# A change to a kernel

A Trainium2 kernel in Tile for eight cores. Each change is traced through the code before it is run; then its result is given, and at the end why.

## The inputs

From the reference program:

~~~python
kernel_name = 'mk_seq_preln_d1_jaxref_r4_123956'
~~~

The reference program's inputs, by name, type and shape, before any split over the cores:

~~~text
L0_attn_hidden_states: bfloat16 [2, 2048, 256]
L0_attn_Wq: bfloat16 [256, 256]
L0_attn_bq: bfloat16 [256]
L0_attn_Wqa: bfloat16 [256, 16]
L0_attn_bqa: bfloat16 [16]
L0_attn_Wk: bfloat16 [256, 256]
L0_attn_bk: bfloat16 [256]
L0_attn_Wka: bfloat16 [256, 16]
L0_attn_bka: bfloat16 [16]
L0_attn_Wt: bfloat16 [256, 256]
L0_attn_bt: bfloat16 [256]
L0_ffn_norm_weight: bfloat16 [256]
L0_ffn_router_w: bfloat16 [8, 256]
L0_ffn_sw1: bfloat16 [256, 1024]
L0_ffn_sb1: bfloat16 [1024]
L0_ffn_sw2: bfloat16 [1024, 256]
L0_ffn_sb2: bfloat16 [256]
L0_ffn_ew1: bfloat16 [8, 256, 1024]
L0_ffn_eb1: bfloat16 [8, 1024]
L0_ffn_ew2: bfloat16 [8, 1024, 256]
L0_ffn_eb2: bfloat16 [8, 256]
~~~

## The kernel

This version passes the check below. Parts that the changes do not touch are left out, as marked.

~~~python
from contextlib import ExitStack
from concourse import mybir
from concourse.replica_groups import get_cc_xor_peer_info
import concourse.bass as bass
bf = mybir.dt.bfloat16
f32 = mybir.dt.float32
i16 = mybir.dt.int16
i32 = mybir.dt.int32
u32 = mybir.dt.uint32
ALU = mybir.AluOpType
ACT = mybir.ActivationFunctionType
AX = mybir.AxisListType
ENG = mybir.EngineType
def input_shard_spec():
    return {"L0_attn_hidden_states": ("core_a", ("core_b", "hbm"), None)}
def kernel(tc, ins, outs):
    nc = tc.nc
    out = outs[0]
    G = [list(range(8))]
    V, S, P, T = nc.vector, nc.scalar, nc.gpsimd, nc.tensor
    pid = V.partition_id()
    b4 = V.snap((pid // 4) * 4, min_val=0, max_val=4)
    x_in = ins["L0_attn_hidden_states"]
    def after(late, early):
        tc.add_manual_dep(late.ins, early.ins.name,
                          mybir.DependencyInfo(mybir.DependencyClass.Sync, mybir.DependencyReason.DATA), reason="pace")
    with ExitStack() as es:
        cp = es.enter_context(tc.sbuf_pool(name="const", bufs=1))
        wp = es.enter_context(tc.sbuf_pool(name="wts", bufs=1))
        sp = es.enter_context(tc.sbuf_pool(name="work", bufs=1))
        rp = es.enter_context(tc.sbuf_pool(name="rot", bufs=2))
# ... lines 32 to 34 left out
        psm = es.enter_context(tc.psum_pool(name="psm", bufs=2))
        es.enter_context(tc.manual_schedule(engines={ENG.PE, ENG.SP, ENG.DVE, ENG.Activation, ENG.Pool}))
        def mm(shape, dt=f32):
            return pmm.tile(shape, dt, name="mm", tag="mm")
        def sm(shape, dt=f32):
            return psm.tile(shape, dt, name="sm", tag="sm")
        def wt(name, shape):
            return wp.tile(shape, bf, name=name)
        bj = cp.tile([128, 9], f32, name="bj")
        V.memset(bj[:], 0.0)
        V.tensor_copy(bj[:, 8:9], bj[:, bass.ds(b4, 1)])
        kd = "(k p) n -> p k n"
        xb = sp.tile([128, 4, 256], bf, name="xb")
        xsrc = x_in[0].rearrange("(p a) d -> p a d", a=4)
        Wq, Wk, Wt_ = wt("Wq", [128, 2, 256]), wt("Wk", [128, 2, 256]), wt("Wt", [128, 2, 256])
        Wqa, Wka = wt("Wqa", [128, 2, 16]), wt("Wka", [128, 2, 16])
        nc.sync.dma_start(out=xb[:, 0:2], in_=xsrc[:, 0:2])
# ... lines 52 to 54 left out
        nc.sync.dma_start(out=Wk[:], in_=ins["L0_attn_Wk"][:, :].rearrange(kd, p=128))
        vecs = wt("vecs", [128, 4, 2])
        nc.sync.dma_start(out=Wka[:], in_=ins["L0_attn_Wka"][:, :].rearrange(kd, p=128))
        for i, n in enumerate(("L0_attn_bq", "L0_attn_bk", "L0_ffn_norm_weight", "L0_attn_bt")):
            nc.sync.dma_start(out=vecs[:, i], in_=ins[n][:].rearrange("(k p) -> p k", p=128))
        nc.sync.dma_start(out=Wt_[:], in_=ins["L0_attn_Wt"][:, :].rearrange(kd, p=128))
        rw, rows, sb2r = wt("rw", [8, 256]), wt("rows", [2, 256]), wt("sb2r", [1, 256])
        nc.sync.dma_start(out=rw[:], in_=ins["L0_ffn_router_w"][:, :])
        for i, n in enumerate(("L0_attn_bq", "L0_attn_bt")):
            nc.sync.dma_start(out=rows[i:i + 1, :], in_=ins[n][:].unsqueeze(0))
        nc.sync.dma_start(out=sb2r[:], in_=ins["L0_ffn_sb2"][:].unsqueeze(0))
        sb1, eb1, eb2 = wt("sb1", [128, 8]), wt("eb1", [128, 8, 8]), wt("eb2", [8, 256])
        sw1, sw2 = wt("sw1", [128, 2, 1024]), wt("sw2", [128, 8, 256])
        w2r = "(p m) n -> p m n"
        early = wp.tile([128, 4, 2048], bf, name="ew_early", tag="ew_early")
        ew1 = [early[:, 2 * e].rearrange("p (k n) -> p k n", k=2) for e in range(2)]
        ew2 = [early[:, 2 * e + 1].rearrange("p (m n) -> p m n", m=8) for e in range(2)]
        ew1 += [wt(f"ew1_{e}", [128, 2, 1024])[:] for e in range(2, 8)]
        ew2 += [wt(f"ew2_{e}", [128, 8, 256])[:] for e in range(2, 8)]
        def load_big(t, src, gate):
            after(nc.sync.dma_start(out=t, in_=src), gate)
        def load_expert(e, which, gate):
            if which == 1:
                load_big(ew1[e], ins["L0_ffn_ew1"][e].rearrange(kd, p=128), gate)
            else:
                load_big(ew2[e], ins["L0_ffn_ew2"][e].rearrange(w2r, m=8), gate)
        onesb = cp.tile([128, 128], bf, name="onesb")
        P.memset(onesb[:], 1.0)
        identb = cp.tile([128, 128], bf, name="identb")
        P.affine_select(out=identb[:], in_=onesb[:], compare_op=ALU.is_equal, fill=0.0, base=0,
                        pattern=[[-1, 128]], channel_multiplier=1)
        cneg = cp.tile([128, 256], bf, name="cneg")
        P.memset(cneg[:], -1.0 / 256.0)
        Cm = cp.tile([128, 2, 256], bf, name="Cm")
        P.affine_select(out=Cm[:], in_=cneg[:].unsqueeze(1).to_broadcast([128, 2, 256]), compare_op=ALU.not_equal,
                        fill=255.0 / 256.0, base=0, pattern=[[128, 2], [-1, 256]], channel_multiplier=1)
        expo = cp.tile([128, 4], f32, name="expo")
        P.memset(expo[:], -0.5)
        onesf = cp.tile([128, 128], f32, name="onesf")
        P.memset(onesf[:], 1.0)
        warm = cp.tile([128, 1], f32, name="warm")
        S.activation(warm[:], onesb[:, 0:1], ACT.Exp)
        st = sp.tile([128, 4, 6], f32, name="st")
        mv = sp.tile([128, 4, 2], f32, name="mv")
        rs1 = sp.tile([128, 4], f32, name="rs1")
        xT = sp.tile([128, 2, 512], bf, name="xT")
        def tr_w(W):
            pt = mm([128, 2, 256], bf)
            for ki in range(2):
                for ko in range(2):
                    T.transpose(pt[:, ko, ki * 128:(ki + 1) * 128], W[:, ki, ko * 128:(ko + 1) * 128], identb[:])
            return pt
        def center(W, transposed):
            pt = mm([128, 2, 256])
            for j in range(2):
                for k in range(2):
                    if transposed:
                        T.matmul(pt[:, j], lhsT=W[:, k, j * 128:(j + 1) * 128], rhs=Cm[:, k], start=(k == 0), stop=(k == 1))
                    else:
                        T.matmul(pt[:, j], lhsT=Cm[:, k, j * 128:(j + 1) * 128], rhs=W[:, k], start=(k == 0), stop=(k == 1))
            return pt
        def wtile(name):
            return wp.tile([128, 2, 256], bf, name=name)
        def proj(Wc, a, pt):
            for k in range(2):
                T.matmul(pt[:], lhsT=xT[:, k, a * 128:(a + 1) * 128], rhs=Wc[:, k], start=(k == 0), stop=(k == 1))
        def stats(a):
            V.bn_stats(out=st[:, a], in_=xb[:, a])
            V.bn_aggr(out=mv[:, a], in_=st[:, a])
        def xT_half(h):
            pt = mm([128, 2, 256], bf)
            for a in range(2):
                for k in range(2):
                    T.transpose(pt[:, k, a * 128:(a + 1) * 128], xb[:, 2 * h + a, k * 128:(k + 1) * 128], identb[:])
            return pt
        def warm_pe(n):
            pt = mm([128, 128])
            for _ in range(n):
                T.matmul(pt[:], lhsT=onesb[:], rhs=onesb[:], start=True, stop=True)
# ... lines 134 to 140 left out
        ve1 = sp.tile([128, 4], f32, name="ve1")
        def bn(a):
            V.bn_stats(out=st[:, a], in_=xb[:, a])
        def ag(a):
            V.bn_aggr(out=mv[:, a], in_=st[:, a])
# ... lines 146 to 153 left out
        V.tensor_scalar(out=ve1[:], in0=mv[:, :, 1], scalar1=1e-5, scalar2=None, op0=ALU.add)
        P.tensor_tensor(out=rs1[:], in0=ve1[:], in1=expo[:], op=ALU.pow)
        V.tensor_copy(xT[:, :, 256:512], p1[:])
        hm0 = cp.tile([128, 2, 16], f32, name="hm0")
        hm = cp.tile([128, 2, 16], f32, name="hm")
        P.affine_select(out=hm0[:], in_=onesf[:, :32].rearrange("p (k h) -> p k h", k=2), compare_op=ALU.is_ge, fill=0.0, base=0,
                        pattern=[[128, 2], [-16, 16]], channel_multiplier=1)
        P.affine_select(out=hm[:], in_=hm0[:], compare_op=ALU.is_ge, fill=0.0, base=15,
                        pattern=[[-128, 2], [16, 16]], channel_multiplier=-1)
# ... lines 163 to 167 left out
        Wqq = sp.tile([128, 2, 16], bf, name="Wqq")
        V.tensor_scalar(out=Wqq[:], in0=pf[:], scalar1=0.25, scalar2=None, op0=ALU.mult)
        pWqc = center(Wq, False)
        Wqc = wtile("Wqc")
        S.copy(Wqc[:], pWqc[:])
        triu = cp.tile([128, 128], bf, name="triu")
        P.affine_select(out=triu[:], in_=onesb[:], compare_op=ALU.is_gt, fill=0.0, base=0,
                        pattern=[[1, 128]], channel_multiplier=-1)
        iot = cp.tile([128, 1024], i16, name="iot")
        P.iota(iot[:], pattern=[[1, 1024]], base=0, channel_multiplier=0)
        io8 = cp.tile([128, 8, 8], f32, name="io8")
        P.iota(io8[:], pattern=[[0, 8], [1, 8]], base=0, channel_multiplier=0, allow_small_or_imprecise_dtypes=True)
        def score_mm(LT, W):
            ps = sm([128, 4, 16])
            for a in range(4):
                for k in range(2):
                    T.matmul(ps[:, a], lhsT=LT[:, k, a * 128:(a + 1) * 128], rhs=W[:, k], start=(k == 0), stop=(k == 1))
            return ps
        def b4h(ap):
            return ap.unsqueeze(1).to_broadcast([128, 4, 16])
        def soft_max(ps, tag, fill1, fill2, fill3):
            sc = sp.tile([128, 4, 16], f32, name="sc" + tag)
            V.tensor_tensor(out=sc[:], in0=ps[:], in1=rs1[:].unsqueeze(2).to_broadcast([128, 4, 16]), op=ALU.mult)
            m16 = sp.tile([128, 16], bf, name="m16" + tag)
            V.tensor_reduce(out=m16[:], in_=sc[:].rearrange("p a h -> p h a"), axis=AX.X, op=ALU.max)
            pT = sm([16, 128], bf)
            T.transpose(pT[:], m16[:], identb[:])
            fill1()
            nm = sp.tile([16, 1], f32, name="nm" + tag)
            V.tensor_reduce(out=nm[:], in_=pT[:], axis=AX.X, op=ALU.max, negate=True)
            mb = sp.tile([16, 128], bf, name="mb" + tag)
            V.tensor_scalar(out=mb[:], in0=onesb[:16, :], scalar1=nm[:], scalar2=None, op0=ALU.mult)
            pa = sm([128, 2, 3, 16])
            T.matmul(pa[:, :, 2], lhsT=mb[:], rhs=identb[:16, :16].unsqueeze(1).to_broadcast([16, 2, 16]), start=True, stop=True)
            fill2()
            d = sp.tile([128, 4, 16], f32, name="d" + tag)
            V.tensor_tensor(out=d[:], in0=sc[:], in1=b4h(pa[:, 0, 2]), op=ALU.add)
            E = sp.tile([128, 4, 16], bf, name="E" + tag)
            S.activation(E[:], d[:], ACT.Exp)
            fill3()
            return E, pa
        def pool_send(E, pa, tok, tag):
# ... lines 210 to 214 left out
            t = sp.tile([128, 2, 3, 16], f32, name="t" + tag)
            V.tensor_tensor(out=t[:], in0=pa[:], in1=hm[:].unsqueeze(2).to_broadcast([128, 2, 3, 16]), op=ALU.mult)
            pay = sp.tile([128, 6], f32, name="pay" + tag)
            V.tensor_reduce(out=pay[:], in_=t[:].rearrange("p k j h -> p (k j) h"), axis=AX.X, op=ALU.add)
            al = sp.tile([128, 8, 6], f32, name="al" + tag)
            with tc.collective(replica_groups=G, shared_outs=[al[:]], sems=1) as cc:
                (recv,) = cc.sems
                inc = cc.remote_dma_broadcast_einops(al[:], pay[:], remote_sem=recv, repeat="R p f -> S p R f")
                cc.wait_inc(recv, inc, acquire=[al[:]])
            return al
        def combine(al, tag, scale=None):
            my = al[:, bass.ds(b4, 4), :].rearrange("p r (k j) -> p r k j", k=2)
            M = sp.tile([128, 2], f32, name="M" + tag)
            first = V.tensor_reduce(out=M[:], in_=my[:, :, :, 2].rearrange("p r k -> p k r"), axis=AX.X, op=ALU.min)
            F = sp.tile([128, 4, 2], f32, name="F" + tag)
            V.tensor_tensor(out=F[:], in0=M[:].unsqueeze(1).to_broadcast([128, 4, 2]), in1=my[:, :, :, 2], op=ALU.subtract)
            F2 = sp.tile([128, 4, 2], f32, name="F2" + tag)
            S.activation(F2[:], F[:], ACT.Exp)
            W = sp.tile([128, 4, 2, 2], f32, name="W" + tag)
            V.tensor_tensor(out=W[:], in0=my[:, :, :, 0:2], in1=F2[:].unsqueeze(3).to_broadcast([128, 4, 2, 2]), op=ALU.mult)
            R = sp.tile([128, 2, 2], f32, name="R" + tag)
            V.tensor_reduce(out=R[:], in_=W[:].rearrange("p r k j -> p k j r"), axis=AX.X, op=ALU.add)
            pr = sp.tile([128, 2], f32, name="pr" + tag)
            ri = sp.tile([128, 2], f32, name="ri" + tag)
            V.reciprocal(ri[:], R[:, :, 1])
            num = R[:, :, 0]
            if scale is not None:
                u = sp.tile([128, 2], f32, name="u" + tag)
                V.tensor_tensor(out=u[:], in0=num, in1=scale[:], op=ALU.mult)
                num = u[:]
            pr = sp.tile([128, 2], f32, name="pr" + tag)
            V.tensor_tensor(out=pr[:], in0=num, in1=ri[:], op=ALU.mult)
            return pr, first
        Qt = sp.tile([128, 4, 256], bf, name="Qt")
        Kt = sp.tile([128, 4, 256], bf, name="Kt")
        Wkc = wtile("Wkc")
        def evac_tok(eng, dst, a, pt):
            if eng is S:
                S.activation(dst[:, a], pt[:], ACT.Copy, scale=rs1[:, a:a + 1])
            else:
                V.tensor_scalar(out=dst[:, a], in0=pt[:], scalar1=rs1[:, a:a + 1], scalar2=None, op0=ALU.mult)
        ps = score_mm(xT, Wqq)
        pWkc = center(Wk, False)
        S.copy(Wkc[:], pWkc[:])
        def tok_tile(Wc, dst, a, eng):
            pt = mm([128, 256])
            proj(Wc, a, pt)
            return lambda: evac_tok(eng, dst, a, pt)
        late = []
        def fq1():
            tok_tile(Wqc, Qt, 0, S)()
        def fq2():
            late.append(tok_tile(Wqc, Qt, 1, S))
            late.append(tok_tile(Wqc, Qt, 2, V))
            late.append(tok_tile(Wqc, Qt, 3, S))
        def fq3():
            for f in late:
                f()
        Eq, paq = soft_max(ps, "q", fq1, fq2, fq3)
        alq = pool_send(Eq, paq, Qt, "q")
        vecf = cp.tile([128, 4, 2], f32, name="vecf")
        V.tensor_copy(vecf[:], vecs[:])
        Wka25 = sp.tile([128, 2, 16], f32, name="Wka25")
        V.tensor_scalar(out=Wka25[:], in0=Wka[:], scalar1=0.25, scalar2=None, op0=ALU.mult)
        Wkab = sp.tile([128, 2, 16], f32, name="Wkab")
        V.tensor_tensor(out=Wkab[:], in0=Wka25[:], in1=vecf[:, 0].unsqueeze(2).to_broadcast([128, 2, 16]), op=ALU.mult)
        kT = sp.tile([128, 2, 512], bf, name="kT")
# ... lines 282 to 287 left out
        after(nc.sync.dma_start(out=sb1[:], in_=ins["L0_ffn_sb1"][:].rearrange("(p m) -> p m", m=8)), g1)
        after(nc.sync.dma_start(out=eb2[:], in_=ins["L0_ffn_eb2"][:, :]), g1)
        load_big(sw1[:], ins["L0_ffn_sw1"][:, :].rearrange(kd, p=128), g1)
        load_big(sw2[:], ins["L0_ffn_sw2"][:, :].rearrange(w2r, m=8), g1)
        Wa = sp.tile([128, 2, 16], bf, name="Wa")
# ... lines 293 to 296 left out
        qT = sp.tile([128, 2, 512], bf, name="qT")
        def q_transposed(k):
            pt = mm([128, 512], bf)
            for a in range(4):
                T.transpose(pt[:, a * 128:(a + 1) * 128], Qt[:, a, k * 128:(k + 1) * 128], identb[:])
            S.activation(qT[:, k], pt[:], ACT.Identity, bias=vecf[:, 0, k:k + 1])
        q_transposed(0)
        ps = score_mm(kT, Wa)
        pq = sp.tile([128, 2], f32, name="pq")
        V.tensor_tensor(out=pq[:], in0=pr1[:], in1=vecf[:, 0], op=ALU.add)
        bkq = sp.tile([128, 2], f32, name="bkq")
        x1p = [pacc.tile([128, 2, 256], f32, name=f"x1p{h}") for h in range(2)]
        def x1(a):
            return x1p[a // 2][:, a % 2]
        def acc_mm(a, lhsT, rhs, start=False, stop=False):
            T.matmul(x1(a), lhsT=lhsT, rhs=rhs, start=start, stop=stop, skip_group_check=True)
        q_transposed(1)
        def fk1():
            for a in (0, 1):
                acc_mm(a, identb[:], xb[:, a], start=(a % 2 == 0))
        def fk2():
            for a in (2, 3):
                acc_mm(a, identb[:], xb[:, a], start=(a % 2 == 0))
            acc_mm(0, identb[:], Qt[:, 0])
        def fk3():
            V.tensor_tensor(out=bkq[:], in0=pq[:], in1=vecf[:, 1], op=ALU.mult)
        Ek, pak = soft_max(ps, "k", fk1, fk2, fk3)
        alk = pool_send(Ek, pak, Kt, "k")
        sb1f = cp.tile([128, 8], f32, name="sb1f")
        P.tensor_copy(sb1f[:], sb1[:])
        eoS = []
        for i in range(2):
            t = sp.tile([128, 2, 512], bf, name=f"eoS{i}")
# ... lines 330 to 337 left out
        Rf = sp.tile([128, 2, 8], f32, name="Rf")
        V.tensor_tensor(out=Rf[:], in0=prw[:], in1=vecf[:, 2].unsqueeze(2).to_broadcast([128, 2, 8]), op=ALU.mult)
        def split(dst, src):
            V.tensor_copy(dst[:, :, 0:8], src)
            V.tensor_tensor(out=dst[:, :, 8:16], in0=src, in1=dst[:, :, 0:8], op=ALU.subtract)
        RH = sp.tile([128, 2, 16], bf, name="RH")
        split(RH, Rf[:])
        for a in range(4):
            if a:
                acc_mm(a, identb[:], Qt[:, a])
            acc_mm(a, onesb[0:2, :], rows[:])
        p = tr_w(Wq)
        def hl_mm(dst, l0, l1, W):
            for i, (k, o) in enumerate(((0, 0), (1, 0), (0, 8), (1, 8))):
                T.matmul(dst, lhsT=(l0, l1)[k], rhs=W[:, k, o:o + 8], start=(i == 0), stop=(i == 3))
        pwr = sm([128, 2, 8])
        for j in range(2):
            hl_mm(pwr[:, j], WtT[:, 0, j * 128:(j + 1) * 128], WtT[:, 1, j * 128:(j + 1) * 128], RH)
        warm_pe(8)
        def s48(name):
            return sp.tile([128, 4, 8], f32, name=name)
        def s4(name):
            return sp.tile([128, 4], f32, name=name)
        def bc(ap):
            return ap.unsqueeze(2).to_broadcast([128, 4, 8])
        def be(ap):
            return ap.unsqueeze(1).to_broadcast([128, 4, 8])
        pr2, g2 = combine(alk, "k", pq)
        S.copy(WqT[:], p[:])
        load_expert(0, 1, g2)
        after(nc.sync.dma_start(out=eb1[:], in_=ins["L0_ffn_eb1"][:, :].rearrange("e (p m) -> p e m", m=8)), g2)
# ... lines 369 to 372 left out
        pk = sp.tile([128, 2], f32, name="pk")
        V.tensor_tensor(out=pk[:], in0=pr2[:], in1=bkq[:], op=ALU.add)
        Wts = sp.tile([128, 2, 256], bf, name="Wts")
        for k in range(2):
            V.tensor_scalar(out=Wts[:, k], in0=Wt_[:, k], scalar1=pk[:, k:k + 1], scalar2=None, op0=ALU.mult)
        WtR = sp.tile([128, 2, 8], f32, name="WtR")
        V.tensor_copy(WtR[:], pwr[:])
        bqb = sp.tile([128, 2, 128], bf, name="bqb")
        btb = sp.tile([128, 2, 128], bf, name="btb")
# ... lines 382 to 384 left out
        RHm = sp.tile([128, 2, 8], f32, name="RHm")
        for k in range(2):
            V.scalar_tensor_tensor(out=RHm[:, k], in0=WtR[:, k], scalar=pk[:, k:k + 1], in1=Rf[:, k], op0=ALU.mult, op1=ALU.add)
        RM = sp.tile([128, 2, 16], bf, name="RM")
        def x1_tile(a):
            for k in range(2):
                acc_mm(a, qT[:, k, a * 128:(a + 1) * 128], Wts[:, k], stop=(k == 1))
        for a in range(4):
            x1_tile(a)
        st2 = sp.tile([128, 4, 6], f32, name="st2")
        mv2 = sp.tile([128, 4, 2], f32, name="mv2")
        fr, nb2, ve2 = s4("fr"), s4("nb2"), s4("ve2")
        hh = sp.tile([128, 4, 256], bf, name="hh")
        nT = sp.tile([128, 2, 512], bf, name="nT")
        def bn2(a):
            V.bn_stats(out=st2[:, a], in_=x1(a))
        def ag2(a):
            V.bn_aggr(out=mv2[:, a], in_=st2[:, a])
        def pow2(h):
            hs = slice(2 * h, 2 * h + 2)
            V.tensor_scalar(out=ve2[:, hs], in0=mv2[:, hs, 1], scalar1=1.0 + 1e-8, scalar2=1e-13, op0=ALU.mult, op1=ALU.add)
            P.tensor_tensor(out=fr[:, hs], in0=ve2[:, hs], in1=expo[:, hs], op=ALU.pow)
        def ln2_apply(h):
            hs = slice(2 * h, 2 * h + 2)
            V.scalar_tensor_tensor(out=nb2[:, hs], in0=mv2[:, hs, 0], scalar=-1.0, in1=fr[:, hs], op0=ALU.mult, op1=ALU.mult)
            a = 2 * h
            V.tensor_scalar(out=hh[:, a], in0=x1(a), scalar1=mv2[:, a, 0:1], scalar2=fr[:, a:a + 1],
                            op0=ALU.subtract, op1=ALU.mult)
            a = 2 * h + 1
            S.activation(hh[:, a], x1(a), ACT.Identity, scale=fr[:, a:a + 1], bias=nb2[:, a:a + 1])
            pt = mm([128, 2, 256], bf)
            for a in range(2):
                for k in range(2):
                    T.transpose(pt[:, k, a * 128:(a + 1) * 128], hh[:, 2 * h + a, k * 128:(k + 1) * 128], identb[:])
            return pt
        def ln2_evac(h, pt):
            V.tensor_scalar(out=nT[:, 0, h * 256:(h + 1) * 256], in0=pt[:, 0], scalar1=vecf[:, 2, 0:1], scalar2=None, op0=ALU.mult)
            S.activation(nT[:, 1, h * 256:(h + 1) * 256], pt[:, 1], ACT.Copy, scale=vecf[:, 2, 1:2])
        bn2(0)
        bn2(1)
        ag2(0)
        ag2(1)
        bn2(2)
        pow2(0)
        bn2(3)
        ag2(2)
        ag2(3)
        split(RM, RHm[:])
        pow2(1)
        pb = sm([128, 6, 8])
        for a in range(4):
            sl = slice(a * 128, (a + 1) * 128)
            hl_mm(pb[:, a], xT[:, 0, sl], xT[:, 1, sl], RH)
        hl_mm(pb[:, 4], onesb[:], onesb[:], RH)
        hl_mm(pb[:, 5], btb[:, 0], btb[:, 1], RH)
        pg_ = sm([128, 3, 8])
        for j in range(2):
            hl_mm(pg_[:, j], WqT[:, 0, j * 128:(j + 1) * 128], WqT[:, 1, j * 128:(j + 1) * 128], RM)
        hl_mm(pg_[:, 2], bqb[:, 0], bqb[:, 1], RM)
        GM = sp.tile([128, 2, 16], bf, name="GM")
        csb = sp.tile([128, 2, 8], f32, name="csb")
        base = s48("base")
        pt0 = ln2_apply(0)
        split(GM, pg_[:, 0:2])
        pt1 = ln2_apply(1)
        ln2_evac(0, pt0)
        V.tensor_copy(csb[:], pb[:, 4:6])
        V.tensor_tensor(out=base[:], in0=pb[:, 0:4], in1=be(csb[:, 1]), op=ALU.add)
        V.tensor_tensor(out=base[:], in0=base[:], in1=be(pg_[:, 2]), op=ALU.add)
        pl = sm([128, 5, 8])
        hl_mm(pl[:, 4], onesb[:], onesb[:], GM)
        for a in range(4):
            sl = slice(a * 128, (a + 1) * 128)
            hl_mm(pl[:, a], xT[:, 0, sl], xT[:, 1, sl], GM)
        ln2_evac(1, pt1)
        lg, lgm, lm2, cg = s48("lg"), s48("lgm"), s48("lm2"), sp.tile([128, 8], f32, name="cg")
        V.tensor_copy(cg[:], pl[:, 4])
        V.tensor_tensor(out=lm2[:], in0=be(csb[:, 0]), in1=bc(mv2[:, :, 0]), op=ALU.mult)
        V.tensor_tensor(out=lgm[:], in0=be(cg[:]), in1=bc(mv[:, :, 0]), op=ALU.mult)
        V.tensor_tensor(out=lm2[:], in0=base[:], in1=lm2[:], op=ALU.subtract)
        V.tensor_tensor(out=lg[:], in0=pl[:, 0:4], in1=lgm[:], op=ALU.subtract)
        V.tensor_tensor(out=lg[:], in0=lg[:], in1=bc(rs1[:]), op=ALU.mult)
        V.tensor_tensor(out=lg[:], in0=lg[:], in1=lm2[:], op=ALU.add)
        V.tensor_tensor(out=lg[:], in0=lg[:], in1=bc(fr[:]), op=ALU.mult)
        gsh = sp.tile([128, 8, 512], bf, name="gsh")
        def shared1(m, eng):
            ph = mm([128, 512])
            for k in range(2):
                T.matmul(ph[:], lhsT=sw1[:, k, m::8], rhs=nT[:, k], start=(k == 0), stop=(k == 1))
            if eng is S:
                S.activation(gsh[:, m], ph[:], ACT.Relu, bias=sb1f[:, m:m + 1])
            else:
                V.tensor_scalar(out=gsh[:, m], in0=ph[:], scalar1=sb1f[:, m:m + 1], scalar2=0.0, op0=ALU.add, op1=ALU.max)
        def shared2(a):
            for m in range(8):
                acc_mm(a, gsh[:, m, a * 128:(a + 1) * 128], sw2[:, m])
            acc_mm(a, onesb[0:1, :], sb2r[:])
        shared1(0, S)
        ex, pr = s48("ex"), s48("pr")
        S.activation(ex[:], lg[:], ACT.Exp, scale=-1.0)
        V.tensor_scalar(out=ex[:], in0=ex[:], scalar1=1.0, scalar2=None, op0=ALU.add)
        V.reciprocal(pr[:], ex[:])
        mx8 = s48("mx8")
        ix8 = sp.tile([128, 4, 8], u32, name="ix8")
        for a in range(4):
            V.max(out=mx8[:, a], in_=pr[:, a])
        for a in range(4):
            V.max_index(out=ix8[:, a], in_max=mx8[:, a], in_values=pr[:, a])
        ixf = sp.tile([128, 4, 2], f32, name="ixf")
        V.tensor_copy(ixf[:], ix8[:, :, 0:2])
        oh = sp.tile([128, 4, 2, 8], f32, name="oh")
        V.tensor_tensor(out=oh[:], in0=io8[:].rearrange("p (a t) e -> p a t e", a=4),
                        in1=ixf[:].unsqueeze(3).to_broadcast([128, 4, 2, 8]), op=ALU.is_equal)
        mask = sp.tile([128, 4, 8], bf, name="mask")
        V.tensor_tensor(out=mask[:], in0=oh[:, :, 0], in1=oh[:, :, 1], op=ALU.add)
        for m in range(1, 8):
            shared1(m, S)
        pe2 = sm([128, 2, 8], bf)
        for k in range(2):
            T.transpose(pe2[:, k], eb2[:, k * 128:(k + 1) * 128], identb[:8, :8])
        eb2T = sp.tile([128, 2, 8], f32, name="eb2T")
        prk = sm([128, 5, 8])
        for a in range(4):
            T.matmul(prk[:, 4], lhsT=onesb[:], rhs=mask[:, a], start=(a == 0), stop=(a == 3))
# ... lines 509 to 512 left out
        V.tensor_scalar(out=mb_[:], in0=mask[:], scalar1=1024.0, scalar2=-1024.0, op0=ALU.mult, op1=ALU.add)
        ci = sp.tile([1, 8], i32, name="ci")
        V.tensor_scalar(out=ci[:], in0=prk[0:1, 4], scalar1=1.0, scalar2=512.0, op0=ALU.max, op1=ALU.min)
        V.tensor_tensor(out=rk[:], in0=prk[:, 0:4], in1=mb_[:], op=ALU.add)
        cnt = sp.tile([128, 8], f32, name="cnt")
# ... lines 518 to 521 left out
        eb1f = cp.tile([128, 8, 8], f32, name="eb1f")
        P.tensor_copy(eb1f[:], eb1[:])
        shared2(0)
        inc_ = sp.tile([128, 8], f32, name="inc_")
        V.tensor_tensor_scan(out=inc_[:], data0=onesf[:, :8], data1=cnt[:], initial=0.0, op0=ALU.mult, op1=ALU.add)
        off = sp.tile([128, 8], f32, name="off")
        V.tensor_tensor(out=off[:], in0=inc_[:], in1=cnt[:], op=ALU.subtract)
        oi = sp.tile([1, 8], i32, name="oi")
# ... lines 530 to 534 left out
        for nm, eng in (("T", T), ("S", S), ("V", V)):
            sh[nm] = [eng.shape_register(e) for e in range(8)]
            for q in range(2):
                eng.move_shape(sh[nm][4 * q:4 * q + 4], [[(1, n_e[e])] for e in range(4 * q, 4 * q + 4)])
        def dyn(nm, e, ap):
            return ap.shape_from_register(sh[nm][e])
        xga = {}
        Pes = {}
        def build(e):
            Pe = rp.tile([128, 4, 512], bf, name="Pe")
            for a in range(4):
                V.tensor_scalar(out=dyn("V", e, Pe[:, a]), in0=dyn("V", e, iot[:, 0:512]), scalar1=rk[:, a, e:e + 1], scalar2=None, op0=ALU.is_equal)
            Pes[e] = Pe
        def gather(e):
            xga[e] = r4.tile([128, 2, 512], bf, name="xga")
            for k in range(2):
                pg = mm([128, 512])
                for a in range(4):
                    T.matmul(dyn("T", e, pg[:]), lhsT=hh[:, a, k * 128:(k + 1) * 128], rhs=dyn("T", e, Pes[e][:, a]), start=(a == 0), stop=(a == 3))
                S.activation(dyn("S", e, xga[e][:, k]), dyn("S", e, pg[:]), ACT.Copy, scale=vecf[:, 2, k:k + 1])
        build(0)
        shared2(1)
        gather(0)
        build(1)
        shared2(2)
        gather(1)
        _, o_e = nc.values_load_multi_w_load_instructions(oi[0:1, :], engines=[ENG.DVE], min_val=0, max_val=1024,
                                                          skip_runtime_bounds_check_because=why)
        V.tensor_tensor(out=rank[:], in0=rank[:], in1=be(off[:]), op=ALU.add)
        pos, wgt = [], []
        den = s4("den")
        V.tensor_tensor(out=den[:], in0=mx8[:, :, 0], in1=mx8[:, :, 1], op=ALU.add)
        V.tensor_scalar(out=den[:], in0=den[:], scalar1=1e-6, scalar2=None, op0=ALU.add)
# ... lines 568 to 577 left out
        Pw = sp.tile([128, 4, 1024], bf, name="Pw")
        Sm = sp.tile([128, 8, 512], bf, name="Sm")
        def onehots(a):
            t1 = r4.tile([128, 1024], bf, name="t1")
            t2 = r4.tile([128, 1024], bf, name="t2")
            V.tensor_scalar(out=t1[:], in0=iot[:], scalar1=pos[0][:, a:a + 1], scalar2=wgt[0][:, a:a + 1], op0=ALU.is_equal, op1=ALU.mult)
            V.tensor_scalar(out=t2[:], in0=iot[:], scalar1=pos[1][:, a:a + 1], scalar2=wgt[1][:, a:a + 1], op0=ALU.is_equal, op1=ALU.mult)
            P.tensor_tensor(out=Pw[:, a], in0=t1[:], in1=t2[:], op=ALU.add)
        def sm_block(j, copy):
            pt = mm([128, 512], bf)
            for a in range(4):
                T.transpose(pt[:, a * 128:(a + 1) * 128], Pw[:, a, j * 128:(j + 1) * 128], identb[:])
            copy(Sm[:, j], pt[:])
        eoT = sp.tile([128, 2, 1536], bf, name="eoT")
        gs = {}
        def stage1(e):
            g = rp.tile([128, 8, 512], bf, name="g")
            for m in range(8):
                ph = mm([128, 512])
                for k in range(2):
                    T.matmul(dyn("T", e, ph[:]), lhsT=ew1[e][:, k, m::8], rhs=dyn("T", e, xga[e][:, k]), start=(k == 0), stop=(k == 1))
                if m % 2 == 0:
                    S.activation(dyn("S", e, g[:, m]), dyn("S", e, ph[:]), ACT.Relu, bias=eb1f[:, e, m:m + 1])
                else:
                    V.tensor_scalar(out=dyn("V", e, g[:, m]), in0=dyn("V", e, ph[:]), scalar1=eb1f[:, e, m:m + 1], scalar2=0.0, op0=ALU.add, op1=ALU.max)
            gs[e] = g
        def stage2(e):
            for k in range(2):
                po = sm([128, 512])
                for m in range(8):
                    T.matmul(dyn("T", e, po[:]), lhsT=ew2[e][:, m, k * 128:(k + 1) * 128], rhs=dyn("T", e, gs[e][:, m]), start=(m == 0), stop=(m == 7))
                S.activation(dyn("S", e, eoS[e % 2][:, k]), dyn("S", e, po[:]), ACT.Identity, bias=eb2T[:, k, e:e + 1])
        def pack(e):
            V.tensor_copy(eoT[:, :, bass.ds(o_e[e], 512)], eoS[e % 2][:])
        build(2)
        onehots(0)
        onehots(1)
        onehots(2)
        for e in range(8):
            stage1(e)
            if e == 0:
                onehots(3)
            if e >= 2:
                pack(e - 2)
            if e + 2 < 8:
                gather(e + 2)
            if e + 3 < 8:
                build(e + 3)
            if e:
                stage2(e - 1)
            if e == 3:
                ev = wp.tile([128, 4, 7, 256], bf, name="ev", tag="ew_early")
                P.memset(ev[:], 0.0)
            for j in {3: (0, 1), 4: (2, 3), 5: (4, 5), 6: (6, 7)}.get(e, ()):
                sm_block(j, V.tensor_copy)
        stage2(7)
        pack(6)
        pack(7)
        shared2(3)
        eo = sp.tile([128, 8, 256], bf, name="eo", tag="f4")
        for j in range(8):
            pt = mm([128, 256], bf)
            for k in range(2):
                T.transpose(pt[:, k * 128:(k + 1) * 128], eoT[:, k, j * 128:(j + 1) * 128], identb[:])
            (V.tensor_copy if j % 2 else S.copy)(eo[:, j], pt[:])
        of = out[:].flatten_outer_dims().rearrange("(r p a) d -> p r a d", r=8, p=128)
        order = (0, 2, 1, 3)
        obs = {}
        for a in order:
            for j in range(8):
                acc_mm(a, Sm[:, j, a * 128:(a + 1) * 128], eo[:, j], stop=(j == 7))
            ob = sp.tile([128, 256], bf, name=f"ob{a}")
            (V.tensor_copy if a % 2 else S.copy)(ob[:], x1(a))
            obs[a] = ob
        with tc.collective(replica_groups=G, shared_outs=[ev[:]], sems=4) as cc:
            for arm in tc.SwitchCoreId([ENG.Pool]):
                r = arm.logical % 8
                node, first = arm.node_id_4, arm.logical % 128 - r
                if r == 0:
                    cc.wait_entry_barrier(synchronizes=[ev[:]])
                    n = sum(get_cc_xor_peer_info(first + q, q, node_id_4=node).peer_dma_mask.bit_count() for q in range(1, 8))
                    for a in order:
                        cc.wait_inc(cc.sems[a], n, acquire=[ev[:, a]])
                else:
                    to = get_cc_xor_peer_info(first + r, r, node_id_4=node)
                    for a in order:
                        cc.remote_dma(ev[:, a, r - 1], obs[a][:], remote_sem=cc.sems[a], pid=to.peer_pid,
                                      routing_id=to.peer_routing_id, dma_engine_mask=to.peer_dma_mask)
        for a in order:
            nc.sync.dma_start(out=of[:, 0, a], in_=obs[a][:])
            nc.sync.dma_start(out=of[:, 1:8, a], in_=ev[:, a])
~~~

## The check

Each version is built for the chip and then run in the instruction-level simulator with its race detector on. The run must end, and the outputs must be finite and agree with the reference within bounds. A version can fail by a data race, a semaphore race, a deadlock, NaN or inf, wrong values, a read of memory that it has not written, or a refusal by the build. The simulator fills memory that was never written with NaN and refuses most reads of bytes that still belong to an earlier tile. Tile gives a tile its slot at its first write; tiles of one tag take their slots in the order in which the code first writes them, while other ready work may be reordered; a deadlock over slots is found when the kernel is built. The race detector takes semaphore waits and drains, with what follows from them, as order. Queue order serves between TensorE's matmuls and transposes, except in the row-tile case below; on another engine it does not order a compute instruction's write after an earlier compute instruction's read, whatever the distance. It also counts as data races, when nothing orders them, two engines on one PSUM bank and 32-partition quadrant, reads included; two matmuls from different row tiles of one tiling mode into one bank and quadrant; and two Pool instructions in which different Q7 cores both read or both write the same 16 partitions, the cores being counted from each operand's start partition. A wait on an engine's compute instruction covers its earlier compute instructions. Most reads of SBUF or PSUM bytes last written under another tensor's name are refused, padding included.

## Change 1, to the kernel above

~~~diff
--- before.py
+++ after.py
@@ -20,6 +20,7 @@
     V, S, P, T = nc.vector, nc.scalar, nc.gpsimd, nc.tensor
     pid = V.partition_id()
     b4 = V.snap((pid // 4) * 4, min_val=0, max_val=4)
+    b4s = S.snap((S.partition_id() // 4) * 4, min_val=0, max_val=4)
     x_in = ins["L0_attn_hidden_states"]
     def after(late, early):
         tc.add_manual_dep(late.ins, early.ins.name,
@@ -40,7 +41,7 @@
             return psm.tile(shape, dt, name="sm", tag="sm")
         def wt(name, shape):
             return wp.tile(shape, bf, name=name)
-        bj = cp.tile([128, 9], f32, name="bj")
+        bj = cp.tile([128, 10], f32, name="bj")
         V.memset(bj[:], 0.0)
         V.tensor_copy(bj[:, 8:9], bj[:, bass.ds(b4, 1)])
         kd = "(k p) n -> p k n"
@@ -58,11 +59,12 @@
         for i, n in enumerate(("L0_attn_bq", "L0_attn_bk", "L0_ffn_norm_weight", "L0_attn_bt")):
             nc.sync.dma_start(out=vecs[:, i], in_=ins[n][:].rearrange("(k p) -> p k", p=128))
         nc.sync.dma_start(out=Wt_[:], in_=ins["L0_attn_Wt"][:, :].rearrange(kd, p=128))
-        rw, rows, sb2r = wt("rw", [8, 256]), wt("rows", [2, 256]), wt("sb2r", [1, 256])
+        rw, rows = wt("rw", [8, 256]), wt("rows", [128, 2, 256])
+        P.memset(rows[:], 0.0)
         nc.sync.dma_start(out=rw[:], in_=ins["L0_ffn_router_w"][:, :])
         for i, n in enumerate(("L0_attn_bq", "L0_attn_bt")):
-            nc.sync.dma_start(out=rows[i:i + 1, :], in_=ins[n][:].unsqueeze(0))
-        nc.sync.dma_start(out=sb2r[:], in_=ins["L0_ffn_sb2"][:].unsqueeze(0))
+            nc.sync.dma_start(out=rows[i:i + 1, 0], in_=ins[n][:].unsqueeze(0))
+        nc.sync.dma_start(out=rows[0:1, 1], in_=ins["L0_ffn_sb2"][:].unsqueeze(0))
         sb1, eb1, eb2 = wt("sb1", [128, 8]), wt("eb1", [128, 8, 8]), wt("eb2", [8, 256])
         sw1, sw2 = wt("sw1", [128, 2, 1024]), wt("sw2", [128, 8, 256])
         w2r = "(p m) n -> p m n"
@@ -94,6 +96,7 @@
         P.memset(onesf[:], 1.0)
         warm = cp.tile([128, 1], f32, name="warm")
         S.activation(warm[:], onesb[:, 0:1], ACT.Exp)
+        S.copy(bj[:, 9:10], bj[:, bass.ds(b4s, 1)])
         st = sp.tile([128, 4, 6], f32, name="st")
         mv = sp.tile([128, 4, 2], f32, name="mv")
         rs1 = sp.tile([128, 4], f32, name="rs1")
@@ -193,12 +196,10 @@
             pT = sm([16, 128], bf)
             T.transpose(pT[:], m16[:], identb[:])
             fill1()
-            nm = sp.tile([16, 1], f32, name="nm" + tag)
+            nm = sp.tile([16, 1], bf, name="nm" + tag)
             V.tensor_reduce(out=nm[:], in_=pT[:], axis=AX.X, op=ALU.max, negate=True)
-            mb = sp.tile([16, 128], bf, name="mb" + tag)
-            V.tensor_scalar(out=mb[:], in0=onesb[:16, :], scalar1=nm[:], scalar2=None, op0=ALU.mult)
             pa = sm([128, 2, 3, 16])
-            T.matmul(pa[:, :, 2], lhsT=mb[:], rhs=identb[:16, :16].unsqueeze(1).to_broadcast([16, 2, 16]), start=True, stop=True)
+            T.matmul(pa[:, :, 2], lhsT=nm[:].to_broadcast([16, 128]), rhs=identb[:16, :16].unsqueeze(1).to_broadcast([16, 2, 16]), start=True, stop=True)
             fill2()
             d = sp.tile([128, 4, 16], f32, name="d" + tag)
             V.tensor_tensor(out=d[:], in0=sc[:], in1=b4h(pa[:, 0, 2]), op=ALU.add)
@@ -224,12 +225,12 @@
             return al
         def combine(al, tag, scale=None):
             my = al[:, bass.ds(b4, 4), :].rearrange("p r (k j) -> p r k j", k=2)
+            my_s = al[:, bass.ds(b4s, 4), :].rearrange("p r (k j) -> p r k j", k=2)
             M = sp.tile([128, 2], f32, name="M" + tag)
             first = V.tensor_reduce(out=M[:], in_=my[:, :, :, 2].rearrange("p r k -> p k r"), axis=AX.X, op=ALU.min)
-            F = sp.tile([128, 4, 2], f32, name="F" + tag)
-            V.tensor_tensor(out=F[:], in0=M[:].unsqueeze(1).to_broadcast([128, 4, 2]), in1=my[:, :, :, 2], op=ALU.subtract)
             F2 = sp.tile([128, 4, 2], f32, name="F2" + tag)
-            S.activation(F2[:], F[:], ACT.Exp)
+            for k in range(2):
+                S.activation(F2[:, :, k], my_s[:, :, k, 2], ACT.Exp, scale=-1.0, bias=M[:, k:k + 1])
             W = sp.tile([128, 4, 2, 2], f32, name="W" + tag)
             V.tensor_tensor(out=W[:], in0=my[:, :, :, 0:2], in1=F2[:].unsqueeze(3).to_broadcast([128, 4, 2, 2]), op=ALU.mult)
             R = sp.tile([128, 2, 2], f32, name="R" + tag)
@@ -263,8 +264,8 @@
         late = []
         def fq1():
             tok_tile(Wqc, Qt, 0, S)()
+            tok_tile(Wqc, Qt, 1, S)()
         def fq2():
-            late.append(tok_tile(Wqc, Qt, 1, S))
             late.append(tok_tile(Wqc, Qt, 2, V))
             late.append(tok_tile(Wqc, Qt, 3, S))
         def fq3():
@@ -301,22 +302,25 @@
                 T.transpose(pt[:, a * 128:(a + 1) * 128], Qt[:, a, k * 128:(k + 1) * 128], identb[:])
             S.activation(qT[:, k], pt[:], ACT.Identity, bias=vecf[:, 0, k:k + 1])
         q_transposed(0)
+        warm_pe(6)
         ps = score_mm(kT, Wa)
         pq = sp.tile([128, 2], f32, name="pq")
         V.tensor_tensor(out=pq[:], in0=pr1[:], in1=vecf[:, 0], op=ALU.add)
         bkq = sp.tile([128, 2], f32, name="bkq")
         x1p = [pacc.tile([128, 2, 256], f32, name=f"x1p{h}") for h in range(2)]
         def x1(a):
-            return x1p[a // 2][:, a % 2]
+            return x1p[a % 2][:, a // 2]
         def acc_mm(a, lhsT, rhs, start=False, stop=False):
             T.matmul(x1(a), lhsT=lhsT, rhs=rhs, start=start, stop=stop, skip_group_check=True)
         q_transposed(1)
+        warm_pe(4)
         def fk1():
             for a in (0, 1):
-                acc_mm(a, identb[:], xb[:, a], start=(a % 2 == 0))
+                acc_mm(a, identb[:], xb[:, a], start=(a < 2))
+            warm_pe(2)
         def fk2():
             for a in (2, 3):
-                acc_mm(a, identb[:], xb[:, a], start=(a % 2 == 0))
+                acc_mm(a, identb[:], xb[:, a], start=(a < 2))
             acc_mm(0, identb[:], Qt[:, 0])
         def fk3():
             V.tensor_tensor(out=bkq[:], in0=pq[:], in1=vecf[:, 1], op=ALU.mult)
@@ -345,7 +349,7 @@
         for a in range(4):
             if a:
                 acc_mm(a, identb[:], Qt[:, a])
-            acc_mm(a, onesb[0:2, :], rows[:])
+            acc_mm(a, onesb[:], rows[:, 0])
         p = tr_w(Wq)
         def hl_mm(dst, l0, l1, W):
             for i, (k, o) in enumerate(((0, 0), (1, 0), (0, 8), (1, 8))):
@@ -353,7 +357,6 @@
         pwr = sm([128, 2, 8])
         for j in range(2):
             hl_mm(pwr[:, j], WtT[:, 0, j * 128:(j + 1) * 128], WtT[:, 1, j * 128:(j + 1) * 128], RH)
-        warm_pe(8)
         def s48(name):
             return sp.tile([128, 4, 8], f32, name=name)
         def s4(name):
@@ -389,54 +392,33 @@
         def x1_tile(a):
             for k in range(2):
                 acc_mm(a, qT[:, k, a * 128:(a + 1) * 128], Wts[:, k], stop=(k == 1))
-        for a in range(4):
+        for a in (0, 2, 1, 3):
             x1_tile(a)
         st2 = sp.tile([128, 4, 6], f32, name="st2")
         mv2 = sp.tile([128, 4, 2], f32, name="mv2")
         fr, nb2, ve2 = s4("fr"), s4("nb2"), s4("ve2")
-        hh = sp.tile([128, 4, 256], bf, name="hh")
-        nT = sp.tile([128, 2, 512], bf, name="nT")
+        hh = [sp.tile([128, 256], bf, name=f"hh{a}") for a in range(4)]
+        nT = [sp.tile([128, 512], bf, name=f"nT{k}") for k in range(2)]
         def bn2(a):
             V.bn_stats(out=st2[:, a], in_=x1(a))
         def ag2(a):
             V.bn_aggr(out=mv2[:, a], in_=st2[:, a])
-        def pow2(h):
-            hs = slice(2 * h, 2 * h + 2)
-            V.tensor_scalar(out=ve2[:, hs], in0=mv2[:, hs, 1], scalar1=1.0 + 1e-8, scalar2=1e-13, op0=ALU.mult, op1=ALU.add)
-            P.tensor_tensor(out=fr[:, hs], in0=ve2[:, hs], in1=expo[:, hs], op=ALU.pow)
-        def ln2_apply(h):
-            hs = slice(2 * h, 2 * h + 2)
-            V.scalar_tensor_tensor(out=nb2[:, hs], in0=mv2[:, hs, 0], scalar=-1.0, in1=fr[:, hs], op0=ALU.mult, op1=ALU.mult)
-            a = 2 * h
-            V.tensor_scalar(out=hh[:, a], in0=x1(a), scalar1=mv2[:, a, 0:1], scalar2=fr[:, a:a + 1],
-                            op0=ALU.subtract, op1=ALU.mult)
-            a = 2 * h + 1
-            S.activation(hh[:, a], x1(a), ACT.Identity, scale=fr[:, a:a + 1], bias=nb2[:, a:a + 1])
-            pt = mm([128, 2, 256], bf)
-            for a in range(2):
-                for k in range(2):
-                    T.transpose(pt[:, k, a * 128:(a + 1) * 128], hh[:, 2 * h + a, k * 128:(k + 1) * 128], identb[:])
-            return pt
-        def ln2_evac(h, pt):
-            V.tensor_scalar(out=nT[:, 0, h * 256:(h + 1) * 256], in0=pt[:, 0], scalar1=vecf[:, 2, 0:1], scalar2=None, op0=ALU.mult)
-            S.activation(nT[:, 1, h * 256:(h + 1) * 256], pt[:, 1], ACT.Copy, scale=vecf[:, 2, 1:2])
-        bn2(0)
-        bn2(1)
+        for a in (0, 2, 1):
+            bn2(a)
         ag2(0)
-        ag2(1)
-        bn2(2)
-        pow2(0)
         bn2(3)
-        ag2(2)
-        ag2(3)
+        for a in (2, 1, 3):
+            ag2(a)
+        V.tensor_scalar(out=ve2[:], in0=mv2[:, :, 1], scalar1=1.0 + 1e-8, scalar2=1e-13, op0=ALU.mult, op1=ALU.add)
+        P.tensor_tensor(out=fr[:], in0=ve2[:], in1=expo[:], op=ALU.pow)
         split(RM, RHm[:])
-        pow2(1)
         pb = sm([128, 6, 8])
         for a in range(4):
             sl = slice(a * 128, (a + 1) * 128)
             hl_mm(pb[:, a], xT[:, 0, sl], xT[:, 1, sl], RH)
         hl_mm(pb[:, 4], onesb[:], onesb[:], RH)
         hl_mm(pb[:, 5], btb[:, 0], btb[:, 1], RH)
+        warm_pe(12)
         pg_ = sm([128, 3, 8])
         for j in range(2):
             hl_mm(pg_[:, j], WqT[:, 0, j * 128:(j + 1) * 128], WqT[:, 1, j * 128:(j + 1) * 128], RM)
@@ -444,22 +426,38 @@
         GM = sp.tile([128, 2, 16], bf, name="GM")
         csb = sp.tile([128, 2, 8], f32, name="csb")
         base = s48("base")
-        pt0 = ln2_apply(0)
+        warm_pe(8)
         split(GM, pg_[:, 0:2])
-        pt1 = ln2_apply(1)
-        ln2_evac(0, pt0)
         V.tensor_copy(csb[:], pb[:, 4:6])
+        lm2 = s48("lm2")
+        V.tensor_tensor(out=lm2[:], in0=be(csb[:, 0]), in1=bc(mv2[:, :, 0]), op=ALU.mult)
+        V.scalar_tensor_tensor(out=nb2[:], in0=mv2[:, :, 0], scalar=-1.0, in1=fr[:], op0=ALU.mult, op1=ALU.mult)
+        for a in (0, 2, 1, 3):
+            if a % 2 == 0:
+                V.tensor_scalar(out=hh[a][:], in0=x1(a), scalar1=mv2[:, a, 0:1], scalar2=fr[:, a:a + 1],
+                                op0=ALU.subtract, op1=ALU.mult)
+            else:
+                S.activation(hh[a][:], x1(a), ACT.Identity, scale=fr[:, a:a + 1], bias=nb2[:, a:a + 1])
+        pl = sm([128, 5, 8])
+        hl_mm(pl[:, 4], onesb[:], onesb[:], GM)
+        for a in range(4):
+            sl = slice(a * 128, (a + 1) * 128)
+            hl_mm(pl[:, a], xT[:, 0, sl], xT[:, 1, sl], GM)
+        for h in range(2):
+            pts = []
+            for k in range(2):
+                pt = mm([128, 256], bf)
+                for a in range(2):
+                    T.transpose(pt[:, a * 128:(a + 1) * 128], hh[2 * h + a][:, k * 128:(k + 1) * 128], identb[:])
+                pts.append(pt)
+            V.tensor_scalar(out=nT[0][:, h * 256:(h + 1) * 256], in0=pts[0][:], scalar1=vecf[:, 2, 0:1], scalar2=None, op0=ALU.mult)
+            S.activation(nT[1][:, h * 256:(h + 1) * 256], pts[1][:], ACT.Copy, scale=vecf[:, 2, 1:2])
+            if h == 0:
+                warm_pe(6)
         V.tensor_tensor(out=base[:], in0=pb[:, 0:4], in1=be(csb[:, 1]), op=ALU.add)
         V.tensor_tensor(out=base[:], in0=base[:], in1=be(pg_[:, 2]), op=ALU.add)
-        pl = sm([128, 5, 8])
-        hl_mm(pl[:, 4], onesb[:], onesb[:], GM)
-        for a in range(4):
-            sl = slice(a * 128, (a + 1) * 128)
-            hl_mm(pl[:, a], xT[:, 0, sl], xT[:, 1, sl], GM)
-        ln2_evac(1, pt1)
-        lg, lgm, lm2, cg = s48("lg"), s48("lgm"), s48("lm2"), sp.tile([128, 8], f32, name="cg")
+        lg, lgm, cg = s48("lg"), s48("lgm"), sp.tile([128, 8], f32, name="cg")
         V.tensor_copy(cg[:], pl[:, 4])
-        V.tensor_tensor(out=lm2[:], in0=be(csb[:, 0]), in1=bc(mv2[:, :, 0]), op=ALU.mult)
         V.tensor_tensor(out=lgm[:], in0=be(cg[:]), in1=bc(mv[:, :, 0]), op=ALU.mult)
         V.tensor_tensor(out=lm2[:], in0=base[:], in1=lm2[:], op=ALU.subtract)
         V.tensor_tensor(out=lg[:], in0=pl[:, 0:4], in1=lgm[:], op=ALU.subtract)
@@ -470,7 +468,7 @@
         def shared1(m, eng):
             ph = mm([128, 512])
             for k in range(2):
-                T.matmul(ph[:], lhsT=sw1[:, k, m::8], rhs=nT[:, k], start=(k == 0), stop=(k == 1))
+                T.matmul(ph[:], lhsT=sw1[:, k, m::8], rhs=nT[k][:], start=(k == 0), stop=(k == 1))
             if eng is S:
                 S.activation(gsh[:, m], ph[:], ACT.Relu, bias=sb1f[:, m:m + 1])
             else:
@@ -478,10 +476,13 @@
         def shared2(a):
             for m in range(8):
                 acc_mm(a, gsh[:, m, a * 128:(a + 1) * 128], sw2[:, m])
-            acc_mm(a, onesb[0:1, :], sb2r[:])
+            acc_mm(a, onesb[:], rows[:, 1])
         shared1(0, S)
+        shared1(1, S)
         ex, pr = s48("ex"), s48("pr")
         S.activation(ex[:], lg[:], ACT.Exp, scale=-1.0)
+        shared1(2, V)
+        shared1(3, S)
         V.tensor_scalar(out=ex[:], in0=ex[:], scalar1=1.0, scalar2=None, op0=ALU.add)
         V.reciprocal(pr[:], ex[:])
         mx8 = s48("mx8")
@@ -497,8 +498,8 @@
                         in1=ixf[:].unsqueeze(3).to_broadcast([128, 4, 2, 8]), op=ALU.is_equal)
         mask = sp.tile([128, 4, 8], bf, name="mask")
         V.tensor_tensor(out=mask[:], in0=oh[:, :, 0], in1=oh[:, :, 1], op=ALU.add)
-        for m in range(1, 8):
-            shared1(m, S)
+        for m in range(4, 8):
+            shared1(m, V if m == 5 else S)
         pe2 = sm([128, 2, 8], bf)
         for k in range(2):
             T.transpose(pe2[:, k], eb2[:, k * 128:(k + 1) * 128], identb[:8, :8])
@@ -550,7 +551,7 @@
             for k in range(2):
                 pg = mm([128, 512])
                 for a in range(4):
-                    T.matmul(dyn("T", e, pg[:]), lhsT=hh[:, a, k * 128:(k + 1) * 128], rhs=dyn("T", e, Pes[e][:, a]), start=(a == 0), stop=(a == 3))
+                    T.matmul(dyn("T", e, pg[:]), lhsT=hh[a][:, k * 128:(k + 1) * 128], rhs=dyn("T", e, Pes[e][:, a]), start=(a == 0), stop=(a == 3))
                 S.activation(dyn("S", e, xga[e][:, k]), dyn("S", e, pg[:]), ACT.Copy, scale=vecf[:, 2, k:k + 1])
         build(0)
         shared2(1)
@@ -590,48 +591,50 @@
             copy(Sm[:, j], pt[:])
         eoT = sp.tile([128, 2, 1536], bf, name="eoT")
         gs = {}
-        def stage1(e):
-            g = rp.tile([128, 8, 512], bf, name="g")
-            for m in range(8):
-                ph = mm([128, 512])
-                for k in range(2):
-                    T.matmul(dyn("T", e, ph[:]), lhsT=ew1[e][:, k, m::8], rhs=dyn("T", e, xga[e][:, k]), start=(k == 0), stop=(k == 1))
-                if m % 2 == 0:
-                    S.activation(dyn("S", e, g[:, m]), dyn("S", e, ph[:]), ACT.Relu, bias=eb1f[:, e, m:m + 1])
-                else:
-                    V.tensor_scalar(out=dyn("V", e, g[:, m]), in0=dyn("V", e, ph[:]), scalar1=eb1f[:, e, m:m + 1], scalar2=0.0, op0=ALU.add, op1=ALU.max)
-            gs[e] = g
-        def stage2(e):
-            for k in range(2):
-                po = sm([128, 512])
-                for m in range(8):
-                    T.matmul(dyn("T", e, po[:]), lhsT=ew2[e][:, m, k * 128:(k + 1) * 128], rhs=dyn("T", e, gs[e][:, m]), start=(m == 0), stop=(m == 7))
-                S.activation(dyn("S", e, eoS[e % 2][:, k]), dyn("S", e, po[:]), ACT.Identity, bias=eb2T[:, k, e:e + 1])
+        def up(e, m):
+            if m == 0:
+                gs[e] = rp.tile([128, 8, 512], bf, name="g")
+            ph = mm([128, 512])
+            for k in range(2):
+                T.matmul(dyn("T", e, ph[:]), lhsT=ew1[e][:, k, m::8], rhs=dyn("T", e, xga[e][:, k]), start=(k == 0), stop=(k == 1))
+            if m % 2 == 0:
+                S.activation(dyn("S", e, gs[e][:, m]), dyn("S", e, ph[:]), ACT.Relu, bias=eb1f[:, e, m:m + 1])
+            else:
+                V.tensor_scalar(out=dyn("V", e, gs[e][:, m]), in0=dyn("V", e, ph[:]), scalar1=eb1f[:, e, m:m + 1], scalar2=0.0, op0=ALU.add, op1=ALU.max)
+        po = {}
+        def down(e, m):
+            if m == 0:
+                po[e] = [sm([128, 512]) for k in range(2)]
+            for k in range(2):
+                T.matmul(dyn("T", e, po[e][k][:]), lhsT=ew2[e][:, m, k * 128:(k + 1) * 128], rhs=dyn("T", e, gs[e][:, m]), start=(m == 0), stop=(m == 7))
+        def down_out(e):
+            for k in range(2):
+                S.activation(dyn("S", e, eoS[e % 2][:, k]), dyn("S", e, po[e][k][:]), ACT.Identity, bias=eb2T[:, k, e:e + 1])
         def pack(e):
             V.tensor_copy(eoT[:, :, bass.ds(o_e[e], 512)], eoS[e % 2][:])
         build(2)
         onehots(0)
-        onehots(1)
-        onehots(2)
         for e in range(8):
-            stage1(e)
-            if e == 0:
-                onehots(3)
-            if e >= 2:
-                pack(e - 2)
             if e + 2 < 8:
                 gather(e + 2)
-            if e + 3 < 8:
-                build(e + 3)
+            for m in range(8):
+                up(e, m)
+                if e:
+                    down(e - 1, m)
+                if m == 1 and e >= 2:
+                    pack(e - 2)
+                if m == 3 and e + 3 < 8:
+                    build(e + 3)
             if e:
-                stage2(e - 1)
-            if e == 3:
-                ev = wp.tile([128, 4, 7, 256], bf, name="ev", tag="ew_early")
-                P.memset(ev[:], 0.0)
-            for j in {3: (0, 1), 4: (2, 3), 5: (4, 5), 6: (6, 7)}.get(e, ()):
+                down_out(e - 1)
+            if e < 3:
+                onehots(e + 1)
+            for j in {4: (0, 1), 5: (2, 3), 6: (4, 5), 7: (6, 7)}.get(e, ()):
                 sm_block(j, V.tensor_copy)
-        stage2(7)
         pack(6)
+        for m in range(8):
+            down(7, m)
+        down_out(7)
         pack(7)
         shared2(3)
         eo = sp.tile([128, 8, 256], bf, name="eo", tag="f4")
@@ -649,20 +652,20 @@
             ob = sp.tile([128, 256], bf, name=f"ob{a}")
             (V.tensor_copy if a % 2 else S.copy)(ob[:], x1(a))
             obs[a] = ob
+        ev = wp.tile([128, 4, 7, 256], bf, name="ev", tag="ew_early")
         with tc.collective(replica_groups=G, shared_outs=[ev[:]], sems=4) as cc:
-            for arm in tc.SwitchCoreId([ENG.Pool]):
+            for arm in tc.SwitchCoreId([ENG.Pool, ENG.SP]):
                 r = arm.logical % 8
                 node, first = arm.node_id_4, arm.logical % 128 - r
                 if r == 0:
+                    n = sum(get_cc_xor_peer_info(first + q, q, node_id_4=node).peer_dma_mask.bit_count() for q in range(1, 8))
                     cc.wait_entry_barrier(synchronizes=[ev[:]])
-                    n = sum(get_cc_xor_peer_info(first + q, q, node_id_4=node).peer_dma_mask.bit_count() for q in range(1, 8))
                     for a in order:
+                        nc.sync.dma_start(out=of[:, 0, a], in_=obs[a][:])
                         cc.wait_inc(cc.sems[a], n, acquire=[ev[:, a]])
+                        nc.sync.dma_start(out=of[:, 1:8, a], in_=ev[:, a])
                 else:
                     to = get_cc_xor_peer_info(first + r, r, node_id_4=node)
                     for a in order:
                         cc.remote_dma(ev[:, a, r - 1], obs[a][:], remote_sem=cc.sems[a], pid=to.peer_pid,
                                       routing_id=to.peer_routing_id, dma_engine_mask=to.peer_dma_mask)
-        for a in order:
-            nc.sync.dma_start(out=of[:, 0, a], in_=obs[a][:])
-            nc.sync.dma_start(out=of[:, 1:8, a], in_=ev[:, a])
~~~

### Trace

1. Inventory, in the diff's order.
   - `b4s`: a second snapped register, on the Scalar engine.
   - `bj`: 9 to 10 columns; `S.copy` later writes column 9.
   - `rows`: [2,256] becomes [128,2,256], zeroed on Pool, with three DMA row writes; `sb2r` is folded in.
   - `soft_max`: `nm` becomes bf16, `mb` is dropped, and the matmul takes a broadcast `lhsT`.
   - `combine`: `F` is dropped; two activations read `my_s`.
   - `fq1`/`fq2`: one token tile moves; mm tag.
   - `x1`: bank becomes a % 2, half becomes a // 2, start becomes a < 2; `warm_pe` calls are added and removed (mm tag).
   - LN2: `hh` and `nT` are split into separate tiles; pow is done once; `pl` (sm tag), the transposes, the `nT` evacuations and the `base` adds change order.
   - `shared1`: engine choice and placement.
   - Experts: `stage1`/`stage2` become `up`/`down`; two sm tiles `po` are live at once.
   - `ev`: memset removed, allocation moved; output DMAs go into arm 0 with SP in the switch.

2. `bj`. The memset of all ten columns on V comes before both readers. `b4s` is 0 or 4, so `bj[:, bass.ds(b4s, 1)]` reads column 0 or 4, which was written under that name. This closes on `V.memset(bj[:], 0.0)`.

3. `rows`. Is a K = 128 product with all-ones weights still the bias sum? `rows[:, 0]` holds bq and bt in partitions 0 and 1 and zeros elsewhere. `rows[:, 1]` holds sb2 in partition 0. `P.memset(rows[:], 0.0)` precedes the DMAs, and Tile orders the overlapping writes. The sums are unchanged. Growth is about 0.5 KiB per partition net, so no space sum is needed.

4. `soft_max`. A max reduce to bf16 involves no summation, and `m16` was already bf16, so the negated maximum is a value bf16 holds exactly. `nm[:].to_broadcast([16, 128])` is a stationary operand with column step 0. The Trainium skill's TensorE page gives fast weight load a column step range from -1,023 to 1,024, which includes 0. Both operands are bf16 on 16 partitions. The sm slots there: `ps` is freed by `sc`, which V issues before `pT` is needed, so `pa` gets a slot.

5. `combine`. The old form was exp(M - my). The new one is `scale=-1.0, bias=M[:, k:k + 1]`, exp(-my + M), the same value. Both k columns of `F2` are written before `W` reads them. `al` is acquired inside `pool_send`, whose opening lines are partly left out, but the `wait_inc(recv, inc, acquire=[al[:]])` is printed.

6. `x1`. Bank 0 holds a = 0 and 2, bank 1 holds a = 1 and 3. `fk1` issues a = 0 and 1 with start, clearing both banks' bits. `fk2` issues a = 2 and 3 without start on clear bits, so they overwrite. The Trainium skill's PSUM page allows this idiom for disjoint columns, and TensorE writes land in issue order. Nothing is lost.

7. LN2, the sm slots. The pool is `psum_pool(name="psm", bufs=2)`, and every `sm(...)` shares tag "sm". Going by the code order:
   - `pwr` is released by `V.tensor_copy(WtR[:], pwr[:])`, before this section.
   - `pb` takes one slot. Its readers are `csb` and `base = pb[:, 0:4] + ...`.
   - `pg_` takes the other. Its readers are `split(GM, pg_[:, 0:2])` and the second `base` add, `be(pg_[:, 2])`.
   - `pl` is the third tile. Its first write is `hl_mm(pl[:, 4], onesb[:], onesb[:], GM)`.

   Question: can `pl` get a slot at that point? It needs every reader of `pb` to finish, or every reader of `pg_`. Each has an outstanding reader on V, one of the two `base` adds.

8. Position of those adds. V's code order from here is: split, csb, lm2, nb2, hh[0], hh[2], then for h = 0 and 1 `V.tensor_scalar(out=nT[0][:, h * 256:(h + 1) * 256], in0=pts[0][:], ...)`, and only then the two `base` adds. The evacuation for h = 0 reads `pts[0]`, which PE fills with `T.transpose(pt[:, a * 128:...], hh[2 * h + a]...)`. On PE those transposes stand after all twenty `pl` matmuls.

   The loop is therefore: PE at the first `pl` matmul waits for a free sm slot; the slot waits for V's `base` add; that add stands behind V's h = 0 `nT` evacuation; the evacuation waits for PE's transposes; the transposes stand behind the `pl` matmul.

9. Could a scheduler move the `base` adds up? They are data-ready: `csb` and `pg_` are done. The kernel, however, enters `tc.manual_schedule(engines={ENG.PE, ENG.SP, ENG.DVE, ENG.Activation, ENG.Pool})`, naming both PE and DVE, which reads as keeping each engine's order as written. The hand-placed interleaving throughout rests on that. The earlier version put both `base` adds before `pl = sm([128, 5, 8])`, with V's preceding `ln2_evac(0, pt0)` fed by transposes that PE issued earlier, so `pb` was released without needing anything behind `pl`. The cycle is new and independent of data and timing.

10. Could a third slot be free? The count is 2, and no sm tile between `pb` and `pl` is released early. Each sm tile is padded to one bank, and two live tiles cannot share a slot. Nothing breaks the cycle.

11. Remaining places. `shared1` needs `nT[0]` and `nT[1]`, both fully written over h = 0 and 1. `po[e]` takes both sm slots, and `down_out(e)` frees them before `down(e+1, 0)`; at e = 1, e = 4 and the tail, where `down(7, ...)` follows `down_out(6)`, this holds. `g` has two slots: `up(e, 0)` reuses that of e - 2, last read by `down(e-2, 7)` in trip e - 1. `gather(e + 2)` before `up(e)` keeps three `xga` tiles live; the count of `r4` is in left-out lines, so this stays open. `eoS`: trip e packs e - 2 before `down_out(e - 1)` writes the other parity, and pack order still ascends.

12. `ev`. The last readers of `early` are the `down(1, m)` in trip 2. Without the memset, `ev`'s first use is the collective. Core 0 reads only slices that cores 1 to 7 send, after `wait_inc`. Whether the ready signal alone covers the release of `early` is not decided by printed lines, but it comes later than the finding.

13. Weighing. The slot cycle between `pl`, the `base` adds and the `nT` evacuations is met on every schedule in code order, and a slot deadlock is found while the kernel is built, before any simulated access. The `xga` and `ev` doubts are only possible and come later. The forecast is a deadlock over the two sm slots.

Verdict before the run: it deadlocks (chance of passing: 4 in 100).

### Result

The version deadlocked.

~~~text
concourse.bass_interp.DeadlockException: Deadlock detected!
Tile sm_670 (needed by I-671, InstMatmult from kernel.py::356) is waiting for a slot of tag 'sm' (without tag= or offset=, a tile's tag is its name) of pool 'psm' (bufs=2); all of that tag's slots are held by sm_597, sm_635.
If the tiles on a line above must be live at the same time, raise bufs= for their tag or give some of them another tag.
Core 0, ins I-672, InstMatmult from kernel.py::356 deadlocked waiting for instruction I-671, InstMatmult from kernel.py::356 to start in instruction I-672
Core 0, ins I-673, InstMatmult from kernel.py::356 deadlocked waiting for instruction I-672, InstMatmult from kernel.py::356 to start in instruction I-673
Core 0, ins I-678, InstMatmult from kernel.py::356 deadlocked waiting for instruction I-677, InstMatmult from kernels/tile_own_c
~~~

## Trying a fix

Steps 7 and 8 found this fault. Counted from the code, `sm_597` is `pb`, `sm_635` is `pg_`, and `sm_670` is `pl`, whose first matmul is I-671. The quoted message is cut after the PE queue lines, before any V line.

~~~diff
--- before.py
+++ after.py
@@ -439,4 +439,6 @@
             else:
                 S.activation(hh[a][:], x1(a), ACT.Identity, scale=fr[:, a:a + 1], bias=nb2[:, a:a + 1])
+        V.tensor_tensor(out=base[:], in0=pb[:, 0:4], in1=be(csb[:, 1]), op=ALU.add)
+        V.tensor_tensor(out=base[:], in0=base[:], in1=be(pg_[:, 2]), op=ALU.add)
         pl = sm([128, 5, 8])
         hl_mm(pl[:, 4], onesb[:], onesb[:], GM)
@@ -455,6 +457,4 @@
             if h == 0:
                 warm_pe(6)
-        V.tensor_tensor(out=base[:], in0=pb[:, 0:4], in1=be(csb[:, 1]), op=ALU.add)
-        V.tensor_tensor(out=base[:], in0=base[:], in1=be(pg_[:, 2]), op=ALU.add)
         lg, lgm, cg = s48("lg"), s48("lgm"), sp.tile([128, 8], f32, name="cg")
         V.tensor_copy(cg[:], pl[:, 4])
~~~

Both `base` adds now precede the `nT` evacuations on V and need only matmuls issued before `pl`, so `pb` and `pg_` are released without the transposes. Values and tile sizes are unchanged. The risk is a second fault that the deadlock hid: the reuse of the `early` bytes by `ev` without its memset, the output DMAs inside arm 0, or the `xga` slot count in left-out lines. A pass is somewhat likelier than not. Chance of passing: 70 in 100.

The patched version passed the check.

The pass confirms that the two `base` adds were what held the `sm` slots, and that no further fault shows in the check; the patched version was not run on a chip. The patch cures the fault without adding slots. It gives up only the adds' late place behind the `nT` evacuations. They could also stand directly after `V.tensor_copy(csb[:], pb[:, 4:6])`, ahead of the `hh` writes.

## Why change 1 failed

The rule comes from the message: a tile waits until a slot of its tag is free, here one of the two in `psum_pool(name="psm", bufs=2)`. The order comes from the code. Before the change the adds stood before `pl`, behind `ln2_evac(0, pt0)`, whose transposes TensorE had already issued, so no slot waited on work behind `pl`.

On a chip. The build stops while the instructions are being ordered, so no program exists and nothing reaches a chip.

The trace in hindsight. The forecast was right, and steps 7 and 8 decided it. Step 9 read `manual_schedule` as keeping written order, from its name; the deadlock agrees with it.

Step 3 is false where it says "Growth is about 0.5 KiB per partition net". The old `rows` and `sb2r` each took 512 bytes on every partition, since a tile's bytes are reserved on all 128 partitions however few it uses; the new `rows` takes 1,024, so the net growth there is zero. The forecast does not rest on it. Step 11's three live `xga` tiles are right: `gather(e + 2)` now precedes `up(e, 0)`, so tiles e, e + 1 and e + 2 are live.

The patched version keeps `gather`, `ev` and the output DMAs of arm 0 as the change wrote them, so those doubts end without a failure in the simulator.

To carry over. When a change moves a reader of a pool tile later on a manually ordered engine, list which tiles hold the tag's slots at the next first write under that tag. If no slot is free there, check that at least one holder can be released: none of its remaining accesses may stand behind, or wait for, work that is queued behind that first write.
